# A change to a kernel

A Trainium2 kernel in raw Bass for eight cores. Each change is traced through the code before it is run; then its result is given, and at the end why.

## The inputs

The reference program's inputs, by name, type and shape, before any split over the cores:

~~~text
x: float32 [1, 1024, 128]
ctx_1024: float32 [1, 6404, 128]
g_xattn: float32 [2]
g_ffn: float32 [2]
L0_xattn_Wq: float32 [128, 128]
L0_xattn_Wk: float32 [128, 128]
L0_xattn_Wv: float32 [128, 128]
L0_xattn_gru_wih: float32 [384, 128]
L0_xattn_gru_whh: float32 [384, 128]
L0_xattn_gru_bih: float32 [384]
L0_xattn_gru_bhh: float32 [384]
L0_xattn_slot_norm_w: float32 [128]
L0_xattn_input_norm_w: float32 [128]
L0_ffn_centroids: float32 [64, 128]
L0_ffn_expert_biases: float32 [64]
L0_ffn_Ws_up: float32 [128, 64]
L0_ffn_Ws_down: float32 [64, 128]
L0_ffn_W_up: float32 [64, 128, 64]
L0_ffn_W_down: float32 [64, 64, 128]
L1_xattn_Wq: float32 [128, 1024]
L1_xattn_Wkv: float32 [128, 2048]
L1_xattn_Wo: float32 [1024, 128]
L1_xattn_ln_g: float32 [128]
L1_xattn_ln_b: float32 [128]
L1_ffn_w_router: float32 [128, 8]
L1_ffn_w_gating: float32 [128, 8]
L1_ffn_w_gate: float32 [8, 128, 512]
L1_ffn_w_up: float32 [8, 128, 512]
L1_ffn_w_down: float32 [8, 512, 128]
~~~

## The kernel

This version passes the check below. Parts that the changes do not touch are left out, as marked.

~~~python
import math
import concourse.bass as bass
from concourse import mybir
from contextlib import ExitStack
FP32 = mybir.dt.float32
BF16 = mybir.dt.bfloat16
FP16 = mybir.dt.float16
ALU = mybir.AluOpType
ACT = mybir.ActivationFunctionType
AX = mybir.AxisListType
NCORES = 8
P = 128
D = 128
# ... lines 14 to 16 left out
M = 6404
FULL = M // P
TAIL = M - FULL * P
UT = -(-M // P)
GT = 4
G = -(-UT // GT)
HEADS, DH = 16, 64
# ... lines 24 to 26 left out
HEAD_SCALE = DH ** -0.5
LIFT = 12 * math.log(2.0)
VAL_SCALE = float(2 ** 20)
# ... lines 30 to 35 left out
assert TO == P and T == INNER and CPE == GT
C_WIN, C_WSLOT, C_BIR, C_BIZ, C_BIN, C_BHR, C_BHZ, C_BHN, C_LNG, C_LNB = range(10)
# ... lines 38 to 46 left out
class Chain:
    def __init__(self, eng, sem, base=0):
        self.eng, self.sem, self.n = eng, sem, base
    def __call__(self, ins):
        self.n = self.n + 1
        ins.then_inc(self.sem, 1)
        self.eng.wait_ge(self.sem, self.n)
# ... lines 54 to 60 left out
def build(nc, a, out):
    with ExitStack() as stack:
        k = Core(nc, stack)
        k.x = k.sb("x_rows", [P, TT, D])
        k.cols = k.sb("cols_sb", [P, 10])
# ... lines 66 to 70 left out
        k.qk_scale = k.sb("q_gain_scale", [P, 1])
# ... lines 72 to 76 left out
        k.bsum = k.sb("gru_bias_sum", [P, 2])
        k.zbias_neg = k.sb("gru_z_bias_less", [P, 1])
        k.win_s = k.sb("win_scaled", [P, 1])
        k.o_bias = k.sb("ln_bias_less_gain", [P, 1])
# ... lines 81 to 87 left out
        k.norm_sems = [k.sem(f"own_norm_{n}") for n in ("root", "row", "turned", "ready", "dve")]
        k.ps = stack.enter_context(nc.psum_tensor("ps", [P, 8, 512], FP32))
        k.ld_x, k.ld_small, k.ld_slot_w, k.ld_w0 = (k.sem(f"ld_{n}") for n in ("x", "small", "slot_w", "w0"))
        with ExitStack() as l0:
            k.slots = k.sb("slots_t", [P, T], FP32, l0)
            k.rows = k.sb("ctx_rows", [P, UT, D + 1], FP32, l0)
            k.slot_w = k.sb("slot_w", [P, 9 * D], FP32, l0)
            k.lnr = k.sb("ctx_ln_r", [P, UT], FP32, l0)
            k.lnm = k.sb("ctx_ln_m", [P, UT], FP32, l0)
# ... lines 97 to 112 left out
class Joins:
# ... lines 114 to 155 left out
    def act_copy(self, act, n, odd):
# ... lines 157 to 159 left out
        scale = self.k.cols[:, C_LNG:C_LNG + 1] if self.ROUNDS[n][0] == "vo" else 1.0
# ... lines 161 to 167 left out
    def dve_copy(self, dve, n, odd):
# ... lines 169 to 171 left out
        scale = self.k.cols[:, C_LNG:C_LNG + 1] if self.ROUNDS[n][0] == "vo" else 1.0
        dve.tensor_scalar(into, product, scale, None, ALU.mult).then_inc(self.copied[n], 1)
CHUNKS = [(0, 8), (8, 20), (20, 36), (36, UT)]
R = 4
class SlotQueries:
    def __init__(self, k, scope):
# ... lines 178 to 183 left out
        self.slots_ready, self.sq_pool, self.sq_act, self.q_ps, self.ss, self.log, self.root, self.scaled, self.high, self.low = (
            k.sem(f"sq_{n}") for n in ("slots", "sq_pool", "sq_act", "q_ps", "ss", "log", "root", "scaled", "high", "low"))
    def products(self, pe, it, h, q_bank):
        pe.wait_ge(self.slots_ready, 2 * it + h + 1)
# ... lines 188 to 191 left out
    def square_first(self, pool, it):
        s = self.k.slots[:, half(0)]
        pool.wait_ge(self.slots_ready, 2 * it + 1)
        pool.tensor_tensor(self.t[0][:, half(0)], s, s, ALU.mult).then_inc(self.sq_pool, 1)
    def square_last(self, act, it):
        act.wait_ge(self.slots_ready, 2 * it + 2)
        act.activation(self.t[0][:, half(1)], self.k.slots[:, half(1)], ACT.Square).then_inc(self.sq_act, 1)
    def roots(self, act, it, ss_banks):
        for h in range(2):
# ... lines 201 to 203 left out
            act.activation(self.t[2][:, half(h)], self.t[1][:, half(h)], ACT.Exp, scale=-0.5).then_inc(self.root, 1)
    def scale(self, dve, it, h, q_bank):
        n = 2 * it + h - 1
        dve.wait_ge(self.root, n)
        dve.wait_ge(self.q_ps, n)
        dve.scalar_tensor_tensor(out=self.t[3][:, half(h)], in0=self.k.ps[:, q_bank, :], scalar=self.k.win_s[:, :],
                                 in1=self.t[2][:, half(h)], op0=ALU.mult, op1=ALU.mult).then_inc(self.scaled, 1)
    def highs(self, act, it):
        for h in range(2):
            act.wait_ge(self.scaled, 2 * it + h - 1)
            act.activation(self.qh[:, half(h)], self.t[3][:, half(h)], ACT.Copy).then_inc(self.high, 1)
    def lows(self, dve, it):
        for h in range(2):
            dve.wait_ge(self.high, 2 * it + h - 1)
# ... lines 218 to 228 stand in the diff
    POOL_ROWS = (1, 3, 6, 8, 9, 10, 11)
    def __init__(self, k, scope, q):
        self.k, self.q = k, q
        self.wqv_t = k.sb("slot_wqv_t", [P, 2 * D], FP32, scope)
        self.x_st, self.x_mv = k.sb("n0_stats", [P, TT, 6], FP32, scope), k.sb("n0_mv", [P, TT, 2], FP32, scope)
        self.x_lg, self.x_sc = (k.sb(f"n0_{n}", [P, 2, TT], FP32, scope) for n in ("log", "scale"))
        self.x_ms = k.sb("n0_mean_squares", [P, TT], FP32, scope)
        self.x_rs = k.sb("n0_rms_scale", [P, 3, TT], FP32, scope)
        self.st, self.mv = k.sb("ctx_stats", [P, UT, 6], FP32, scope), k.sb("ctx_mv", [P, UT, 2], FP32, scope)
        self.msq, self.lg, self.recips = (k.sb(f"ctx_{n}", [P, 2, UT], FP32, scope) for n in ("msq", "logs", "root_recips"))
        self.root, self.rms_v = (k.sb(f"ctx_{n}", [P, UT], FP32, scope) for n in ("root", "rms_v"))
        self.mask = k.sb("row_mask", [P, 1], FP32, scope)
        free = k.n_rows[:, :, :, :].rearrange("p t a d -> p (t a d)").bitcast(FP32)
        self.xn = free[:, 4 * INNER:5 * INNER].rearrange("p (c d) -> p c d", d=D)
        self.xr = free[:, 5 * INNER:5 * INNER + TT * D].rearrange("p (i d) -> p i d", d=D)
# ... lines 244 to 253 stand in the diff
            k.sem(f"c_{n}") for n in ("stats", "aggr", "mask", "msq", "roots", "scaled", "ln_scaled", "rows_act", "rows_pool", "turned", "pth", "ptl"))
    SMALL = ("cols", "gates", "cent_t", "bias_e", "rout_w")
    def chunk_of(self, j):
        return [lo <= j < hi for lo, hi in CHUNKS].index(True)
    def tiles_of(self, g):
        return range(GT * g, min(GT * g + GT, UT))
    def bank_of(self, g):
# ... lines 261 to 268 stand in the diff
        sp.dma_start(k.x[:, :, :], a["x"].rearrange("(i p) d -> p i d", p=P)).then_inc(k.ld_x, 16)
        body = a["ctx"][0, 0:FULL * P, :].rearrange("(p j) d -> p j d", j=FULL)
        for c, (lo, hi) in enumerate(CHUNKS):
            hi = min(hi, FULL)
            sp.dma_start(k.rows[:, lo:hi, 0:D], body[:, lo:hi, :]).then_inc(k.ld_ctx[c], 16)
            if c == 0:
                sp.dma_start(k.slot_w[:, :], a["slot_w"]).then_inc(k.ld_slot_w, 16)
                for dst, name in zip((k.cols, k.gates, k.cent, k.bias_e, k.rout), self.SMALL):
# ... lines 277 to 283 stand in the diff
        pool.tensor_copy(k.ident_h[:, :], k.ident[:, :]).then_inc(self.ident_ready, 1)
        chain(pool.memset(self.mask[:, :], 1.0))
        pool.affine_select(out=self.mask[:, :], in_=self.mask[:, :], compare_op=ALU.is_ge,
                           fill=0.0, base=TAIL - P, pattern=[[0, 1]], channel_multiplier=1).then_inc(self.mask_ready, 1)
        pool.wait_ge(self.xr_scaled, 1)
        for i in range(1, TT, 2):
            pool.tensor_scalar(self.xr[:, i, :], k.x[:, i, :], self.x_rs[:, 1, i:i + 1], self.x_rs[:, 2, i:i + 1],
                               ALU.mult, ALU.add).then_inc(self.xr_pool, 1)
        for c in range(2):
            pool.wait_ge(self.scaled, c + 1)
            for j in self.POOL_ROWS:
                if self.chunk_of(j) == c:
                    pool.tensor_scalar(k.rows[:, j, 0:D], k.rows[:, j, 0:D], self.rms_v[:, j:j + 1], 1.0,
                                       ALU.mult, ALU.mult).then_inc(self.rows_pool, 1)
            if c == 0:
# ... lines 299 to 304 stand in the diff
        dve.memset(k.mean_w[:, :], 1.0 / D)
        dve.memset(k.zero_h[:, :], 0.0)
        dve.memset(k.eps5[:, :], 1e-5)
        dve.memset(k.eps6[:, :], SLOT_EPS).then_inc(self.consts, 1)
        dve.memset(k.wvo[:, :, D], 1.0 / D)
        dve.memset(k.rows[:, :, D], VAL_SCALE)
        dve.wait_ge(k.ld_x, 16)
# ... lines 312 to 321 left out
        dve.wait_ge(k.ld_ctx[0], 16)
        self.stats(dve, 0, 4)
        dve.wait_ge(self.x_scaled, 1)
        dve.wait_ge(self.x_root, 2)
        dve.tensor_tensor(self.x_rs[:, 1, :], self.x_sc[:, 0, :], self.x_rs[:, 0, :], ALU.mult)
        dve.tensor_tensor(self.x_rs[:, 2, :], self.x_sc[:, 1, :], self.x_rs[:, 0, :], ALU.mult).then_inc(self.xr_scaled, 1)
        self.stats(dve, 4, 8)
# ... lines 329 to 335 stand in the diff
        dve.tensor_scalar(q.t[0][:, half(1)], k.ps[:, self.XR_BANK + 1, :], 1.0, None, ALU.mult).then_inc(self.xr_last, 1)
        self.stats(dve, 10, 20)
        self.squares(dve, 1)
        dve.wait_ge(self.win_ready, 1)
        for h in range(2):
            dve.wait_ge(self.q_high, h + 1)
# ... lines 342 to 348 stand in the diff
        for j in range(lo, hi):
            dve.wait_ge(self.stats_done, j + 1)
            dve.bn_aggr(self.mv[:, j, :], self.st[:, j, :]).then_inc(self.aggr_done, 1)
    def squares(self, dve, c):
        lo, hi = CHUNKS[c]
        msq, mv = self.msq, self.mv
        dve.wait_ge(self.aggr_done, hi)
        self.chain(dve.tensor_tensor(msq[:, 0, lo:hi], mv[:, lo:hi, 0], mv[:, lo:hi, 0], ALU.mult))
# ... lines 357 to 412 stand in the diff
        pe.wait_ge(self.consts, 1)
        keep_awake(k, pe, self.Q_BANK, 24)
        pe.wait_ge(self.ident_ready, 1)
        for h in range(2):
            pe.wait_ge(self.xr_act, 2 * h + 2)
            pe.wait_ge(self.xr_pool, 2 * h + 2)
            for i in range(4 * h, 4 * h + 4):
# ... lines 420 to 436 left out
    def turn(self, pe, g):
        ts = self.tiles_of(g)
# ... lines 439 to 441 left out
        for s, j in enumerate(ts):
            ins = pe.transpose(self.k.ps[:, self.bank_of(g), tile(s)], self.k.rows[:, j, 0:D], self.k.ident[:, :])
        ins.then_inc(self.turned, 1)
    def tensor_step(self, pe, j):
        if j in self.TURNS:
            self.turn(pe, self.TURNS[j])
        elif j in self.SLOTS:
            h = self.SLOTS[j]
# ... lines 450 to 453 left out
    def bank_free(self, pe, j):
        pe.wait_ge(self.low_done, 2 + sum(step < j for step in self.TURNS))
        halves_before = sum(step < j for step in self.SLOTS)
        if halves_before:
            pe.wait_ge(self.q.slots_ready, halves_before)
    def scalar(self, act):
        k, q, ps = self.k, self.q, self.k.ps
        self.act_chain = chain = Chain(act, self.a_ch)
# ... lines 462 to 478 left out
        act.wait_ge(k.ld_small, 16 * len(self.SMALL))
        act.activation(k.wqk[:, :], ps[:, self.W_BANK, 0:D], ACT.Copy, scale=k.cols[:, C_WSLOT:C_WSLOT + 1]).then_inc(self.w_copied, 1)
        self.roots(act, 0)
        act.wait_ge(self.scaled, 1)
        self.scaled_rows(act, [j for j in range(8) if j not in self.POOL_ROWS])
# ... lines 484 to 491 left out
        act.activation(k.wvi[:, :], ps[:, self.W_BANK, 0:3 * D], ACT.Copy, scale=k.cols[:, C_WIN:C_WIN + 1]).then_inc(self.w_copied, 1)
    def roots(self, act, c):
        lo, hi = CHUNKS[c]
        act.wait_ge(self.msq_ready, c + 1)
        self.act_chain(act.activation(self.lg[:, :, lo:hi], self.msq[:, :, lo:hi], ACT.Ln))
        act.activation(self.recips[:, :, lo:hi], self.lg[:, :, lo:hi], ACT.Exp, scale=-0.5)
        act.activation(self.root[:, lo:hi], self.lg[:, 0, lo:hi], ACT.Exp, scale=0.5).then_inc(self.roots_done, 1)
    def scaled_rows(self, act, js):
        for j in js:
            act.activation(self.k.rows[:, j, 0:D], self.k.rows[:, j, 0:D], ACT.Copy, scale=self.rms_v[:, j:j + 1]).then_inc(self.rows_act, 1)
    def high(self, act, g):
        ts = self.tiles_of(g)
# ... lines 504 to 509 stand in the diff
        if j - 2 in self.SLOTS:
            h = self.SLOTS[j - 2]
            act.wait_ge(self.xn_turned, h + 1)
# ... lines 513 to 522 stand in the diff
    whh = [k.slot_w[:, D * (6 + n):D * (7 + n)] for n in range(3)]
    qh, ql, e, el, t, slots_ready = sq.qh, sq.ql, sq.e, sq.el, sq.t, sq.slots_ready
    LEAD = 3
    LAST_CUT = 608
    def cut(j):
        return 0 if j < UT - 2 else LAST_CUT
    mx, nb, sums, rec = (k.sb(f"slot_{n}", [P, R, 1], FP32, scope) for n in ("mx", "nb", "sums", "rec"))
    vh, vl = (k.sb(n, [P, R, D + 1], FP16, scope) for n in ("slot_vh", "slot_vl"))
# ... lines 531 to 539 left out
    u_dve, u_act, ut_ps, ut_sb, r_ps, z_ps, n_ps, r_ready, z_ready, zh_ready, rh_ready, n_ready, g_dve, own_turned = (
        k.sem(f"sg_{n}") for n in ("u_dve", "u_act", "ut_ps", "ut_sb", "r_ps", "z_ps", "n_ps", "r", "z", "zh", "rh", "n", "dve", "own_turned"))
    joins, opening = Joins(k, scope), Opening(k, scope, sq)
    ACC = 4
    acc = [ps[:, ACC + i // 3, (D + 1) * (i % 3):(D + 1) * (i % 3) + D + 1] for i in range(TT)]
    AWAKE_OWN = 6
    AWAKE, AWAKE_GATES = 9, 10
    OWN_CUT = UT - 3
# ... lines 548 to 555 stand in the diff
                {3 + 6 * n: LN_COUNT[0] + LN_COUNT[1] + n for n in range(LN_COUNT[2])})
    def own_only(it):
        return it == LAST
    def tiles(it):
        return range(1 if own_only(it) else TT)
    def halves(it):
        return [slice(0, TO)] if own_only(it) else [half(0), half(1)]
    def gates_before(it):
# ... lines 564 to 575 left out
    def ln_row(it, j):
        return LN_ROWS[it].get(j)
    def ln_turn(it, j):
        return LN_TURNS[it].get(j)
    def ln_bank(it):
        return 5 if own_only(it) else 7
    with nc.Block() as block:
        @block.sync
        def _(sp):
            opening.load(sp, a)
# ... lines 586 to 592 left out
        def _(pe):
            opening.tensor(pe)
            for it in range(NITER):
                n0, own = it * UT, own_only(it)
                if it:
                    sq.products(pe, it, 0, 2)
                    for h in range(2):
                        sq.mean_squares(pe, it, h, h)
                    sq.products(pe, it, 1, 3)
                def scores(j):
# ... lines 603 to 605 left out
                    if not it and j % GT == 0:
                        pe.wait_ge(opening.low_done, j // GT + 1)
                    if j == 0 and it:
                        for h in range(2):
                            pe.wait_ge(sq.high, 2 * it + h - 1)
# ... lines 611 to 613 left out
                        for h in range(2):
                            pe.wait_ge(sq.low, 2 * it + h + 1)
# ... lines 616 to 618 left out
                    for h in range(2):
                        if j == 0:
                            pe.wait_ge(sq.low, h + 1)
# ... lines 622 to 668 left out
                        pe.matmul(ps[:, ACC + n, :], k.zero_h[:, 0:P], k.zero_h[:, :], start=True, stop=False, skip_group_check=True)
                if it:
                    zero_sums()
                width = halves(it)[0].stop
                def gate(bank, n, h, of_slots, first, stop):
                    lhs, rhs = (whh[n], slots) if of_slots else (wvi[:, n * D:n * D + D], t[4])
                    return pe.matmul(ps[:, bank + h, 0:width], lhs, rhs[:, halves(it)[h]], start=first, stop=stop)
                def early_gates(j):
# ... lines 677 to 682 stand in the diff
                    scores(j)
                if not it:
                    pe.wait_ge(opening.xr_copied, 1)
                    pe.wait_ge(opening.xr_last, 1)
                    pe.wait_ge(opening.w_copied, 2)
                    zero_sums()
                if own:
                    for j in range(UT + 1):
# ... lines 691 to 698 left out
                        turn_ln(ln_turn(it, j))
# ... lines 700 to 713 left out
                else:
                    for j in range(UT):
# ... lines 716 to 722 left out
                        if not it and (j in opening.TURNS or j in opening.SLOTS or ln_turn(it, j) is not None):
                            opening.bank_free(pe, j)
                            if sum(step < j for step in LN_STEPS[0]):
                                pe.wait_ge(nt_done, sum(step < j for step in LN_STEPS[0]))
                            opening.tensor_step(pe, j)
                        turn_ln(ln_turn(it, j))
# ... lines 729 to 753 left out
            pe.wait_ge(slots_ready, 2 * NITER + 1)
            pe.transpose(ps[:, 0, 0:P], slots[:, 0:TO], k.ident[:, :]).then_inc(own_turned, 1)
        @block.scalar
        def _(act):
            opening.scalar(act)
            for it in range(NITER):
                n0, own = it * UT, own_only(it)
                if it:
                    act.preload_act_table_set("natural_log_exp_and_others")
                    sq.square_last(act, it)
                    sq.roots(act, it, (0, 1))
                    sq.highs(act, it)
                def turned_ln(n):
                    if n is None:
                        return
                    act.wait_ge(nt_ps, n + 1)
                    act.activation(k.n_t[:, n, :, :], ps[:, ln_bank(it), 0:2 * P].rearrange("p (a n) -> p a n", a=2),
                                   ACT.Copy).then_inc(nt_done, 1)
                def ln_high(n):
                    if n is not None:
                        act.wait_ge(opening.ln_scaled, opening.chunk_of(n) + 1)
                        act.activation(k.n_rows[:, n, 0, :], k.rows[:, n, 0:D], ACT.Identity, bias=k.lnm[:, n:n + 1],
                                       scale=k.lnr[:, n:n + 1]).then_inc(nh_ready, 1)
# ... lines 777 to 783 left out
                def rows_high(j):
                    act.wait_ge(rec_ready, n0 + j + 1)
                    act.activation(vh[:, j % R, :], k.rows[:, j, :], ACT.Copy, scale=rec[:, j % R, :]).then_inc(vh_ready, 1)
                if own:
                    for j in range(UT + 1):
                        if j < UT:
                            exps(j)
                        if j >= 1:
                            rows_high(j - 1)
                        turned_ln(ln_turn(it, j - 3))
                    for odd in range(2):
                        joins.act_copy(act, 0, odd)
# ... lines 796 to 801 stand in the diff
                        ln_high(ln_row(it, j))
                act.preload_act_table(ACT.Sigmoid)
                if it == 0:
                    act.activation(k.tg[:, :], k.gates[:, :], ACT.Tanh)
                r, z, hn_r, n_t, u_t, z_not = t
                g0, width = gates_before(it), halves(it)[0].stop
                last = len(halves(it)) - 1
                def new(h, at):
                    act.wait_ge(rh_ready, g0 + h + 1)
                    act.activation(ps[:, GR + h, 0:width], hn_r[:, at], ACT.Tanh, bias=k.cols[:, C_BIN:C_BIN + 1]).then_inc(n_ready, 1)
# ... lines 812 to 821 left out
                for h, at in enumerate(halves(it)):
                    act.wait_ge(r_ps, g0 + h + 1)
                    act.activation(r[:, at], ps[:, GR + h, 0:width], ACT.Sigmoid, bias=k.bsum[:, 0:1]).then_inc(r_ready, 1)
# ... lines 825 to 827 left out
                    act.activation(z[:, at], ps[:, GZ + h, 0:width], ACT.Sigmoid, bias=k.bsum[:, 1:2]).then_inc(z_ready, 1)
                    if h:
                        act.activation(z_not[:, at], ps[:, GZ + h, 0:width], ACT.Sigmoid, bias=k.zbias_neg[:, :], scale=-1.0).then_inc(zn_act, 1)
# ... lines 831 to 837 left out
        def _(pool):
            opening.gpsimd(pool)
            for it in range(NITER):
                n0, own = it * UT, own_only(it)
                def ln_low(n):
# ... lines 843 to 846 left out
                    pool.wait_ge(opening.ln_scaled, opening.chunk_of(n) + 1)
                    pool.tensor_scalar(n32[:, :], k.rows[:, n, 0:D], k.lnr[:, n:n + 1], k.lnm[:, n:n + 1],
                                       ALU.mult, ALU.add).then_inc(n32_ready, 1)
                    pool.wait_ge(n32_ready, n + 1)
                    pool.wait_ge(nh_ready, n + 1)
                    pool.tensor_tensor(k.n_rows[:, n, 1, :], n32[:, :], k.n_rows[:, n, 0, :], ALU.subtract).then_inc(nl_ready, 1)
                for j in range(UT):
                    q = j % R
                    if own:
                        if j >= R:
                            pool.wait_ge(pv_done, n0 + j - R + 1)
                        if j % 2 == 0:
                            pool.wait_ge(exp_done, n0 + j + 1)
                            pool.tensor_tensor(el[:, q, 0:TO], e[:, q, 0:TO], top(e[:, q, 0:TO]), ALU.subtract).then_inc(el_pool, 1)
# ... lines 861 to 865 left out
                        pool.tensor_scalar(v32[:, :], k.rows[:, j, :], rec[:, q, :], None, ALU.mult).then_inc(v32_ready, 1)
                        pool.wait_ge(v32_ready, j + 1)
                        pool.wait_ge(vh_ready, n0 + j + 1)
                        pool.tensor_tensor(vl[:, q, :], v32[:, :], vh[:, q, :], ALU.subtract).then_inc(vl_ready, 1)
                        continue
                    pool.wait_ge(exp_done, n0 + j + 1)
                    if j >= R:
# ... lines 873 to 878 stand in the diff
                    if h == 0:
                        pool.tensor_scalar(t[5][:, at], t[1][:, at], -1.0, 1.0, ALU.mult, ALU.add).then_inc(zn_pool, 1)
                    pool.tensor_tensor(t[3][:, at], t[1][:, at], slots[:, at], ALU.mult).then_inc(zh_ready, 1)
                if not own:
                    sq.square_first(pool, it + 1)
        @block.vector
        def _(dve):
            m_chain, g_chain = Chain(dve, m_dve), Chain(dve, g_dve)
            opening.vector(dve)
            for it in range(NITER):
                n0, own = it * UT, own_only(it)
                if own:
                    dve.tensor_scalar(joins.bias[:, :], k.o_bias[:, :].to_broadcast([P, D]), 1.0, None, ALU.mult).then_inc(joins.bias_ready, 1)
                if it:
                    for h in range(2):
                        sq.scale(dve, it, h, 2 + h)
                    sq.lows(dve, it)
                def shift(j):
# ... lines 897 to 901 left out
                    dve.tensor_scalar(nb[:, q, :], mx[:, q, :], -1.0, LIFT, ALU.mult, ALU.add).then_inc(nb_ready, 1)
                def scaled(j):
                    q = j % R
                    dve.wait_ge(exp_done, n0 + j + 1)
                    if j >= R:
                        dve.wait_ge(pv_done, n0 + j - R + 1)
                    dve.reciprocal(rec[:, q, :], sums[:, q, :]).then_inc(rec_ready, 1)
                    if own:
                        if j % 2:
                            dve.tensor_tensor(el[:, q, 0:TO], e[:, q, 0:TO], top(e[:, q, 0:TO]), ALU.subtract).then_inc(el_dve, 1)
                        return
# ... lines 913 to 918 stand in the diff
                                             in1=vh[:, q, :], op0=ALU.mult, op1=ALU.subtract).then_inc(vl_ready, 1)
                def turned_ln(n):
                    if n is None:
                        return
                    dve.wait_ge(nt_ps, n + 1)
                    dve.tensor_scalar(k.n_t[:, n, :, :], ps[:, ln_bank(it), 0:2 * P].rearrange("p (a n) -> p a n", a=2),
                                      1.0, None, ALU.mult).then_inc(nt_done, 1)
                def own_rows_low(j):
# ... lines 927 to 929 left out
                    dve.scalar_tensor_tensor(out=vl[:, q, :], in0=k.rows[:, j, :], scalar=rec[:, q, :],
                                             in1=vh[:, q, :], op0=ALU.mult, op1=ALU.subtract).then_inc(vl_last, 1)
                ahead = 2 if own else 1
                for j in range(ahead):
                    shift(j)
                for j in range(UT):
                    if own:
                        scaled(j)
# ... lines 938 to 949 stand in the diff
                    own_rows_low(UT - 1)
                r, z, hn_r, zh, u_t, z_not = t
                n_t = zh
                g0, width = gates_before(it), halves(it)[0].stop
                def denominators(n):
                    if own:
                        dve.wait_ge(pv_done, n0 + UT)
# ... lines 957 to 961 left out
                    g_chain(dve.tensor_scalar(den[:, 0, of], sums_n, SLOT_EPS * VAL_SCALE, None, ALU.add))
# ... lines 963 to 985 left out
                def new_slots(h):
# ... lines 987 to 989 left out
                    dve.tensor_tensor(slots[:, at], ps[:, GR + h, 0:width], zh[:, at], ALU.add).then_inc(slots_ready, 1)
                for h, at in enumerate(halves(it)):
# ... lines 992 to 994 left out
                    g_chain(dve.scalar_tensor_tensor(out=hn_r[:, at], in0=ps[:, GH + h, 0:width],
                                                     scalar=k.cols[:, C_BHN:C_BHN + 1], in1=r[:, at],
                                                     op0=ALU.add, op1=ALU.mult))
# ... lines 998 to 1000 left out
                    dve.tensor_tensor(hn_r[:, at], ps[:, GN + h, 0:width], hn_r[:, at], ALU.add).then_inc(rh_ready, 1)
# ... lines 1002 to 1006 left out
            dve.scalar_tensor_tensor(out=k.x[:, 0, :], in0=ps[:, 0, 0:P], scalar=k.tg[:, 0:1], in1=k.x[:, 0, :],
                                     op0=ALU.mult, op1=ALU.add)
class OwnNorm:
    CHAINED = 4
    def __init__(self, k, scope, use):
# ... lines 1012 to 1014 left out
        self.mv = k.sb(f"n{use}_mv", [P, 2], FP32, scope)
        self.sc = k.sb(f"n{use}_sc", [P, 2], FP32, scope)
        self.root = k.sb(f"n{use}_root", [P, 1], FP32, scope)
        self.root_ready, self.row_ready, self.turned, self.ready, self.d_ch = k.norm_sems
    def vector(self, dve):
        chain, k, mv, sc = Chain(dve, self.d_ch, self.CHAINED * (self.use - 1)), self.k, self.mv, self.sc
        chain(dve.bn_stats(self.st[:, :], k.x[:, 0, :]))
        chain(dve.bn_aggr(mv[:, :], self.st[:, :]))
        dve.wait_ge(self.root_ready, self.use)
        chain(dve.reciprocal(sc[:, 0:1], self.root[:, :]))
        chain(dve.scalar_tensor_tensor(out=sc[:, 1:2], in0=mv[:, 0:1], scalar=-1.0, in1=sc[:, 0:1], op0=ALU.mult, op1=ALU.mult))
        dve.tensor_scalar(self.xn[:, :], k.x[:, 0, :], sc[:, 0:1], sc[:, 1:2], ALU.mult, ALU.add).then_inc(self.row_ready, 1)
# ... lines 1027 to 1031 left out
    def scalar(self, act, bank, after=ACT.Exp):
        act.wait_ge(self.d_ch, self.CHAINED * (self.use - 1) + 2)
        act.activation(self.root[:, :], self.mv[:, 1:2], ACT.Sqrt, bias=self.k.eps5[:, :]).then_inc(self.root_ready, 1)
# ... lines 1035 to 1037 left out
class FirstExperts:
    UP, TURN, Y = 0, 4, 6
    AHEAD = 4
    def __init__(self, k, scope):
        self.k = k
        self.groups = [range(c, min(c + GT, CH0)) for c in range(0, CH0, GT)]
# ... lines 1044 to 1047 left out
    def cols(self, g):
        return slice(0, len(self.groups[g]) * P)
    def up(self, pe, g):
# ... lines 1051 to 1055 left out
        out = self.k.ps[:, self.UP + g % self.AHEAD, self.cols(g)].rearrange("p (c n) -> p c n", n=P)
# ... lines 1057 to 1081 left out
    def scalar(self, act):
        ps, n = self.k.ps, len(self.groups)
        def inner(g):
# ... lines 1085 to 1087 left out
            act.activation(self.inner[:, g % 2, self.cols(g)], ps[:, self.UP + g % self.AHEAD, self.cols(g)], ACT.Silu).then_inc(self.in_ready, 1)
        def turned(g):
# ... lines 1090 to 1092 left out
            act.activation(self.ht[:, g % 2, self.cols(g)], ps[:, self.TURN + g % 2, self.cols(g)], ACT.Copy).then_inc(self.ht_ready, 1)
# ... lines 1094 to 1098 left out
    def vector(self, dve):
        for g, cs in enumerate(self.groups):
# ... lines 1101 to 1104 left out
            h, inner = (m[:, g % 2, self.cols(g)].rearrange("p (e f) -> p e f", f=F0) for m in (self.h, self.inner))
# ... lines 1106 to 1108 left out
def first_ffn(k, scope, a):
# ... lines 1110 to 1115 left out
    aff_ready, e_ready, zero, d_ch = (k.sem(f"top_{n}") for n in ("aff", "exp", "zero", "dve"))
    NORM_BANK, AFF_BANK = 6, 7
    aff = ps[:, AFF_BANK, 0:E0]
    with nc.Block() as block:
# ... lines 1120 to 1133 left out
        def _(act):
            norm.scalar(act, NORM_BANK, ACT.Silu)
            act.wait_ge(d_ch, 1)
# ... lines 1137 to 1140 left out
        def _(dve):
            norm.vector(dve)
            chain = Chain(dve, d_ch)
            dve.wait_ge(aff_ready, 1)
            chain(dve.tensor_tensor(biased[:, :], aff, k.bias_e[:, :], ALU.add))
# ... lines 1146 to 1149 left out
            chain(dve.scalar_tensor_tensor(out=x.cw[:, 0:E0], in0=sig[:, :], scalar=1.0, in1=rest[:, :], op0=ALU.add, op1=ALU.mult))
            chain(dve.tensor_reduce(total[:, 0:1], x.cw[:, 0:E0], AX.X, ALU.add))
            dve.wait_ge(zero, 1)
            chain(dve.tensor_scalar(x.cw[:, E0:E0 + 1], total[:, 0:1], 2e-8, None, ALU.add))
# ... lines 1154 to 1156 left out
            dve.scalar_tensor_tensor(out=k.x[:, 0, :], in0=ps[:, x.Y, 0:D], scalar=total[:, 1:2], in1=k.x[:, 0, :],
                                     op0=ALU.mult, op1=ALU.add)
class SecondExperts:
# ... lines 1160 to 1196 left out
    def vector(self, dve):
# ... lines 1198 to 1204 left out
        def summed(e):
# ... lines 1206 to 1210 left out
            return dve.scalar_tensor_tensor(out=k.x[:, 0, :], in0=k.ps[:, self.Y + e % 2, 0:D], scalar=self.cw[:, e:e + 1],
                                            in1=k.x[:, 0, :], op0=ALU.mult, op1=ALU.add).then_inc(self.summed, 1)
# ... lines 1213 to 1217 left out
def second_ffn(k, scope, out):
# ... lines 1219 to 1226 left out
    lg_ready, x_ready, e_ready, d_ch, out_done = (k.sem(f"soft_{n}") for n in ("lg", "x", "exp", "dve", "out"))
    NORM_BANK, LOGIT_BANK = 6, 7
    lg = ps[:, LOGIT_BANK, 0:2 * E1].rearrange("p (g e) -> p g e", g=2)
    with nc.Block() as block:
# ... lines 1231 to 1246 left out
        def _(dve):
            norm.vector(dve)
            chain = Chain(dve, d_ch)
            dve.wait_ge(lg_ready, 1)
            chain(dve.tensor_reduce(mx[:, :], lg, AX.X, ALU.max))
            dve.tensor_tensor(logit[:, :, :], lg, mx[:, :].unsqueeze(2).to_broadcast([P, 2, E1]),
                              ALU.subtract).then_inc(x_ready, 1)
            dve.wait_ge(e_ready, 1)
            chain(dve.tensor_reduce(total[:, 0, :], prob[:, :, :], AX.X, ALU.add))
# ... lines 1256 to 1259 left out
            chain(dve.tensor_reduce(cs[:, 0:1], prod[:, :], AX.X, ALU.add))
            chain(dve.tensor_scalar(cs[:, 0:1], cs[:, 0:1], 1e-9, None, ALU.add))
# ... lines 1262 to 1270 left out
def cross_attention(k, scope):
# ... lines 1272 to 1277 left out
    runmax = k.sb("run_max", [P, HEADS, G], FP32, scope)
# ... lines 1279 to 1304 left out
    MAXIMA = [[(h, g) for h in hs for g in range(G)] for hs in HEAD_GROUPS]
# ... lines 1306 to 1324 left out
    side_ready, side_free, kz_ready, qh_ready, ql_ready, o_copied, o_done, y_ch, d_ch = (
        k.sem(f"x_{n}") for n in ("side_ready", "side_free", "kz", "qh", "ql", "o_copied", "o_done", "y", "dve"))
    NORM_BANK, Q_BANK = 7, 0
    with nc.Block() as block:
        @block.tensor
        def _(pe):
# ... lines 1331 to 1338 left out
            def side(use):
# ... lines 1340 to 1343 left out
                if kind == "max":
                    h, g = MAXIMA[n][m]
                    q = q0h[:, tile(h)]
                    lo, hi = g * GT, min(g * GT + GT, FULL)
                    ins = pe.matmul(o[:, 0:(hi - lo) * P].rearrange("p (t n) -> p t n", n=P), q, k.n_t[:, lo:hi, 0, :],
                                    start=True, stop=True)
                    if g == G - 1:
                        at = (hi - lo) * P
                        ins = pe.matmul(o[:, at:at + TAIL], q, k.n_t[:, FULL, 0, P - TAIL:P], start=True, stop=True)
# ... lines 1353 to 1408 left out
        def _(act):
            norm.scalar(act, NORM_BANK)
            for n in range(NG):
                act.wait_ge(qk_ps, n + 1)
                for dst, done in ((q0h, q0h_done), (q0, q0_done)):
                    act.activation(dst[:, cols_of(n)], ps[:, Q_BANK + n, 0:width(n)], ACT.Copy, scale=k.qk_scale[:, :]).then_inc(done, 1)
# ... lines 1415 to 1437 left out
        def _(pool):
            for u in range(STEPS):
                if not is_dve(u):
# ... lines 1441 to 1444 left out
                    pool.tensor_tensor(el[:, q, 0:w], e[:, q, 0:w], top(e[:, q, 0:w]), ALU.subtract).then_inc(pool_low, 1)
        @block.vector
        def _(dve):
            chain, y_chain = Chain(dve, d_ch), Chain(dve, y_ch)
            norm.vector(dve)
            def low_exps(u):
                if u < STEPS and is_dve(u):
# ... lines 1452 to 1455 left out
                    dve.tensor_tensor(el[:, q, 0:w], e[:, q, 0:w], top(e[:, q, 0:w]), ALU.subtract).then_inc(dve_low, 1)
            def side(use):
# ... lines 1458 to 1460 left out
                if kind == "max":
                    h, g = MAXIMA[n][m]
                    keys = (FULL - g * GT) * P + TAIL if g == G - 1 else GT * P
                    dve.tensor_reduce(runmax[:, h, g:g + 1], ps[:, bank(use), 0:keys], AX.X, ALU.max).then_inc(side_free, 1)
                elif kind == "shift":
                    dve.wait_ge(q0_done, n + 1)
                    dve.tensor_tensor(q2[:, 0:w], q0[:, cols_of(n)], ps[:, bank(use), 0:w], ALU.subtract).then_inc(side_free, 1)
                else:
# ... lines 1469 to 1471 left out
                    for i, h in enumerate(hs):
                        y_chain(dve.scalar_tensor_tensor(out=k.o_const[:, :], in0=o[:, i, 0:D], scalar=o_rec[:, h:h + 1],
                                                         in1=k.o_const[:, :], op0=ALU.mult, op1=ALU.add))
                    dve.sem_inc(side_free, 1)
            def spread(n):
# ... lines 1477 to 1479 left out
                dve.tensor_scalar(kz[:, hs, :], cmax[:, hs].unsqueeze(2).to_broadcast([P, len(HEAD_GROUPS[n]), D]),
                                  -LIFT, 1.0 / D, ALU.add, ALU.mult).then_inc(kz_ready, 1)
            def low(n):
                dve.wait_ge(qh_ready, n + 1)
                w = width(n)
                dve.tensor_tensor(ql[:, n % 2, 0:w], q2[:, 0:w], qh[:, n % 2, 0:w], ALU.subtract).then_inc(ql_ready, 1)
# ... lines 1486 to 1502 left out
            dve.scalar_tensor_tensor(out=k.x[:, 0, :], in0=k.o_const[:, :], scalar=k.tg[:, 2:3], in1=k.x[:, 0, :],
                                     op0=ALU.mult, op1=ALU.add)
def kernel(**inputs):
# ... lines 1506 to 1514 left out
    arrays = {
        "ctx": np.ascontiguousarray(a["ctx_1024"]),
        "cols": np.ascontiguousarray(np.stack(
# ... lines 1518 to 1549 left out
~~~

## The check

Each version is built for the chip and then run in the instruction-level simulator with its race detector on. The run must end, and the outputs must be finite and agree with the reference within bounds. A version can fail by a data race, a semaphore race, a deadlock, NaN or inf, wrong values, a read of memory that it has not written, or a refusal by the build. The simulator fills memory that was never written with NaN and refuses most reads of bytes that still belong to an earlier tile.

## Change 1, to the kernel above

~~~diff
--- before.py
+++ after.py
@@ -218,11 +218,11 @@
             dve.tensor_tensor(self.ql[:, half(h)], self.t[3][:, half(h)], self.qh[:, half(h)], ALU.subtract).then_inc(self.low, 1)
 class Opening:
     HEAD = {0: 2, 1: 7}
-    TURNS = {0: 2, 4: 3, 8: 4, **{13 + 4 * n: 5 + n for n in range(G - 5)}}
-    SLOTS = {3: 0, 7: 1}
-    STATS = {**{n: (20 + 2 * n, 22 + 2 * n) for n in range(8)}, **{12 + n: (36 + 2 * n, min(38 + 2 * n, UT)) for n in range(8)}}
-    SQUARES, ROOTS, SCALES = {7: 2, 19: 3}, {8: 2, 20: 3}, {9: 2, 21: 3}
-    LN_SCALES = {1: 0, 5: 1, 10: 2, 22: 3}
+    TURNS = {0: 2, 5: 3, **{9 + 4 * n: 4 + n for n in range(G - 4)}}
+    SLOTS = {3: 0, 44: 1}
+    STATS = {**{n: (20 + 3 * n, min(23 + 3 * n, 36)) for n in range(6)}, **{8 + n: (36 + n, 37 + n) for n in range(UT - 36)}}
+    SQUARES, ROOTS, SCALES = {5: 2, 20: 3}, {6: 2, 21: 3}, {7: 2, 22: 3}
+    LN_SCALES = {1: 0, 3: 1, 9: 2, 24: 3}
     SMALL_STEP = 2
     BANK = 7
     XR_BANK, W_BANK, Q_BANK = 4, 6, 0
@@ -244,10 +244,10 @@
         k.ld_ctx = [k.sem(f"ld_ctx{c}") for c in range(len(CHUNKS))]
         (self.consts, self.ident_ready, self.x_stats, self.x_aggr, self.x_root, self.x_scaled, self.xn_ready, self.xn_turned, self.ms_ready,
          self.xr_scaled, self.xr_act, self.xr_pool, self.xr_turned, self.xr_copied, self.xr_last, self.q_ps, self.q_high, self.win_ready,
-         self.d_ch, self.a_ch, self.p_ch) = (
+         self.small_ready, self.d_ch, self.a_ch, self.p_ch) = (
             k.sem(n) for n in ("consts", "ident", "x_stats", "x_aggr", "x_root", "x_scaled", "xn_ready", "xn_turned", "ms_ready",
                                "xr_scaled", "xr_act", "xr_pool", "xr_turned", "xr_copied", "xr_last", "pro_q_ps", "pro_q_high", "win_ready",
-                               "pro_dve", "pro_act", "pro_pool"))
+                               "small", "pro_dve", "pro_act", "pro_pool"))
         self.w_turned, self.wt_ready, self.w_ps, self.w_copied = (k.sem(f"sw_{n}") for n in ("turned", "wt", "ps", "copied"))
         (self.stats_done, self.aggr_done, self.mask_ready, self.msq_ready, self.roots_done, self.scaled, self.ln_scaled, self.rows_act, self.rows_pool,
          self.turned, self.high_done, self.low_done) = (
@@ -261,8 +261,8 @@
         return self.HEAD.get(g, self.BANK)
     def rows_at(self, j):
         for step, g in self.TURNS.items():
-            if g >= 3 and j in (step - 3, step - 2):
-                return self.tiles_of(g)[2 * (j - step + 3):2 * (j - step + 3) + 2]
+            if g >= 3 and 0 <= j - step + GT < len(self.tiles_of(g)):
+                return self.tiles_of(g)[j - step + GT:j - step + GT + 1]
         return ()
     def load(self, sp, a):
         k = self.k
@@ -277,7 +277,8 @@
                     sp.dma_start(dst[:, :], a[name]).then_inc(k.ld_small, 16)
         sp.dma_start(k.rows[:, FULL, 0:D], a["ctx"][0, M - P:M, :]).then_inc(k.ld_ctx[-1], 16)
     def gpsimd(self, pool):
-        k, chain = self.k, Chain(pool, self.p_ch)
+        k = self.k
+        self.pool_chain = chain = Chain(pool, self.p_ch)
         chain(pool.memset(k.ident[:, :], 0.0))
         chain(pool.affine_select(out=k.ident[:, :], in_=k.ident[:, :], compare_op=ALU.not_equal, fill=1.0,
                                  base=0, pattern=[[-1, P]], channel_multiplier=1))
@@ -299,6 +300,24 @@
                 for i in range(TT):
                     pool.tensor_scalar(self.xn[:, i, :], k.x[:, i, :], self.x_sc[:, 0, i:i + 1], self.x_sc[:, 1, i:i + 1],
                                        ALU.mult, ALU.add).then_inc(self.xn_ready, 1)
+    def gpsimd_step(self, pool, j):
+        if j in self.SQUARES:
+            self.squares_beside(pool, self.SQUARES[j])
+        if j in self.SCALES:
+            self.scales(pool, self.pool_chain, self.SCALES[j])
+        if j in self.LN_SCALES:
+            self.ln_scales(pool, self.LN_SCALES[j])
+        if j == self.SMALL_STEP:
+            pool.wait_ge(self.k.ld_small, 16 * len(self.SMALL))
+            self.small(pool)
+    def squares_beside(self, pool, c):
+        lo, hi = CHUNKS[c]
+        msq, mv = self.msq, self.mv
+        pool.wait_ge(self.aggr_done, hi)
+        pool.tensor_scalar(msq[:, 1, lo:hi], mv[:, lo:hi, 1], 1e-5, None, ALU.add)
+        self.pool_chain(pool.tensor_tensor(msq[:, 0, lo:hi], mv[:, lo:hi, 0], mv[:, lo:hi, 0], ALU.mult))
+        self.pool_chain(pool.tensor_tensor(msq[:, 0, lo:hi], msq[:, 0, lo:hi], mv[:, lo:hi, 1], ALU.add))
+        pool.tensor_scalar(msq[:, 0, lo:hi], msq[:, 0, lo:hi], 1e-6, None, ALU.add).then_inc(self.msq_ready, 1)
     def vector(self, dve):
         k, q, chain = self.k, self.q, Chain(dve, self.d_ch)
         self.chain = chain
@@ -329,7 +348,7 @@
         self.squares(dve, 0)
         dve.wait_ge(k.ld_small, 16 * len(self.SMALL))
         dve.tensor_scalar(k.win_s[:, :], k.cols[:, C_WIN:C_WIN + 1], SLOT_SCALE, None, ALU.mult).then_inc(self.win_ready, 1)
-        self.scales(dve, 0)
+        self.scales(dve, chain, 0)
         dve.wait_ge(k.ld_ctx[1], 16)
         self.stats(dve, 8, 10)
         dve.wait_ge(self.xr_turned, 2)
@@ -342,7 +361,7 @@
             dve.scalar_tensor_tensor(out=q.ql[:, half(h)], in0=k.ps[:, self.Q_BANK + h, :], scalar=k.win_s[:, :],
                                      in1=q.qh[:, half(h)], op0=ALU.mult, op1=ALU.subtract).then_inc(q.low, 1)
         self.low(dve, 0)
-        self.scales(dve, 1)
+        self.scales(dve, chain, 1)
     def stats(self, dve, lo, hi):
         for j in range(lo, hi):
             dve.bn_stats(self.st[:, j, :], self.k.rows[:, j, 0:D]).then_inc(self.stats_done, 1)
@@ -357,56 +376,51 @@
         dve.tensor_scalar(msq[:, 1, lo:hi], mv[:, lo:hi, 1], 1e-5, None, ALU.add)
         dve.scalar_tensor_tensor(out=msq[:, 0, lo:hi], in0=msq[:, 0, lo:hi], scalar=1e-6, in1=mv[:, lo:hi, 1],
                                  op0=ALU.add, op1=ALU.add).then_inc(self.msq_ready, 1)
-    def scales(self, dve, c):
+    def scales(self, eng, chain, c):
         lo, hi = CHUNKS[c]
-        dve.wait_ge(self.roots_done, c + 1)
+        eng.wait_ge(self.roots_done, c + 1)
         if hi == UT:
-            dve.wait_ge(self.mask_ready, 1)
-            self.chain(dve.tensor_tensor(self.recips[:, 0, FULL:UT], self.recips[:, 0, FULL:UT], self.mask[:, :], ALU.mult))
-        dve.tensor_scalar(self.rms_v[:, lo:hi], self.recips[:, 0, lo:hi], VAL_SCALE, None, ALU.mult).then_inc(self.scaled, 1)
-    def ln_scales(self, dve, c):
+            eng.wait_ge(self.mask_ready, 1)
+            chain(eng.tensor_tensor(self.recips[:, 0, FULL:UT], self.recips[:, 0, FULL:UT], self.mask[:, :], ALU.mult))
+        eng.tensor_scalar(self.rms_v[:, lo:hi], self.recips[:, 0, lo:hi], VAL_SCALE, None, ALU.mult).then_inc(self.scaled, 1)
+    def ln_scales(self, pool, c):
         k, (lo, hi) = self.k, CHUNKS[c]
-        dve.scalar_tensor_tensor(out=k.lnr[:, lo:hi], in0=self.recips[:, 1, lo:hi], scalar=1.0 / VAL_SCALE,
-                                 in1=self.root[:, lo:hi], op0=ALU.mult, op1=ALU.mult)
-        self.chain(dve.tensor_tensor(k.lnm[:, lo:hi], self.mv[:, lo:hi, 0], self.recips[:, 1, lo:hi], ALU.mult))
-        ins = dve.tensor_scalar(k.lnm[:, lo:hi], k.lnm[:, lo:hi], -1.0, 1.0, ALU.mult, ALU.add)
+        pool.wait_ge(self.roots_done, c + 1)
+        pool.tensor_scalar(k.lnr[:, lo:hi], self.recips[:, 1, lo:hi], 1.0 / VAL_SCALE, None, ALU.mult)
+        self.pool_chain(pool.tensor_tensor(k.lnm[:, lo:hi], self.mv[:, lo:hi, 0], self.recips[:, 1, lo:hi], ALU.mult))
+        ins = pool.tensor_tensor(k.lnr[:, lo:hi], k.lnr[:, lo:hi], self.root[:, lo:hi], ALU.mult)
         if hi == UT:
-            self.chain(ins)
-            for v in (k.lnr[:, FULL:UT], k.lnm[:, FULL:UT], k.rows[:, FULL, D:D + 1]):
-                ins = dve.tensor_tensor(v, v, self.mask[:, :], ALU.mult)
+            self.pool_chain(ins)
+            for v in (k.lnr[:, FULL:UT], k.rows[:, FULL, D:D + 1]):
+                pool.tensor_tensor(v, v, self.mask[:, :], ALU.mult)
+        ins = pool.tensor_scalar(k.lnm[:, lo:hi], k.lnm[:, lo:hi], -1.0, 1.0, ALU.mult, ALU.add)
+        if hi == UT:
+            self.pool_chain(ins)
+            ins = pool.tensor_tensor(k.lnm[:, FULL:UT], k.lnm[:, FULL:UT], self.mask[:, :], ALU.mult)
         ins.then_inc(self.ln_scaled, 1)
-    def small(self, dve):
+    def small(self, pool):
         k = self.k
-        self.chain(dve.tensor_tensor(k.bsum[:, :], k.cols[:, C_BIR:C_BIZ + 1], k.cols[:, C_BHR:C_BHZ + 1], ALU.add))
-        dve.tensor_scalar(k.qk_scale[:, :], k.cols[:, C_LNG:C_LNG + 1], HEAD_SCALE, None, ALU.mult)
-        self.chain(dve.tensor_tensor(k.o_bias[:, :], k.cols[:, C_LNB:C_LNB + 1], k.cols[:, C_LNG:C_LNG + 1], ALU.subtract))
-        dve.tensor_scalar(k.zbias_neg[:, :], k.bsum[:, 1:2], -1.0, None, ALU.mult)
+        pool.tensor_scalar(k.qk_scale[:, :], k.cols[:, C_LNG:C_LNG + 1], HEAD_SCALE, None, ALU.mult)
+        self.pool_chain(pool.tensor_tensor(k.bsum[:, :], k.cols[:, C_BIR:C_BIZ + 1], k.cols[:, C_BHR:C_BHZ + 1], ALU.add))
+        pool.tensor_tensor(k.o_bias[:, :], k.cols[:, C_LNB:C_LNB + 1], k.cols[:, C_LNG:C_LNG + 1], ALU.subtract)
+        pool.tensor_scalar(k.zbias_neg[:, :], k.bsum[:, 1:2], -1.0, None, ALU.mult).then_inc(self.small_ready, 1)
     def low(self, dve, g):
         ts = self.tiles_of(g)
         at = slice(P * ts[0], P * (ts[-1] + 1))
         dve.wait_ge(self.high_done, g + 1)
         dve.scalar_tensor_tensor(out=self.k.ptl[:, at], in0=self.k.ps[:, self.bank_of(g), 0:len(ts) * P], scalar=1.0 / VAL_SCALE,
                                  in1=self.k.pth[:, at], op0=ALU.mult, op1=ALU.subtract).then_inc(self.low_done, 1)
-    def vector_shifted(self, dve, j):
+    def vector_gap(self, dve, j):
         if j == 0:
             self.low(dve, 1)
         elif j - 3 in self.TURNS:
             self.low(dve, self.TURNS[j - 3])
-    def vector_step(self, dve, j):
         if j in self.STATS:
             lo, hi = self.STATS[j]
             c = self.chunk_of(lo)
             if lo == CHUNKS[c][0]:
                 dve.wait_ge(self.k.ld_ctx[c], 16 * (1 + (c == len(CHUNKS) - 1)))
             self.stats(dve, lo, hi)
-        if j in self.SQUARES:
-            self.squares(dve, self.SQUARES[j])
-        if j in self.SCALES:
-            self.scales(dve, self.SCALES[j])
-        if j in self.LN_SCALES:
-            self.ln_scales(dve, self.LN_SCALES[j])
-        if j == self.SMALL_STEP:
-            self.small(dve)
     def tensor(self, pe):
         k, q, ps = self.k, self.q, self.k.ps
         w = k.slot_w
@@ -504,6 +518,11 @@
         act.wait_ge(self.turned, g + 1)
         act.activation(self.k.pth[:, P * ts[0]:P * (ts[-1] + 1)], self.k.ps[:, self.bank_of(g), 0:len(ts) * P], ACT.Copy,
                        scale=1.0 / VAL_SCALE).then_inc(self.high_done, 1)
+    def scalar_gap(self, act, j):
+        js = self.rows_at(j)
+        if js:
+            act.wait_ge(self.scaled, self.chunk_of(js[0]) + 1)
+            self.scaled_rows(act, js)
     def scalar_step(self, act, j):
         if j - 2 in self.TURNS:
             self.high(act, self.TURNS[j - 2])
@@ -513,10 +532,9 @@
             act.activation(self.k.slots[:, half(h)], self.k.ps[:, self.BANK, :], ACT.Copy).then_inc(self.q.slots_ready, 1)
         if j in self.ROOTS:
             self.roots(act, self.ROOTS[j])
-        js = self.rows_at(j)
-        if js:
-            act.wait_ge(self.scaled, self.chunk_of(js[0]) + 1)
-            self.scaled_rows(act, js)
+        if j == max(self.LN_SCALES) + 1:
+            act.wait_ge(self.ln_scaled, len(CHUNKS))
+            act.wait_ge(self.small_ready, 1)
 def slot_attention(k, scope, sq, a):
     nc, ps, slots = k.nc, k.ps, k.slots
     wvi = k.wvi
@@ -548,8 +566,8 @@
     GR, GZ, GN, GH = 0, 2, 4, 6
     GATES_BESIDE = {UT - 2: (GZ, 1), UT - 1: (GR, 0)}
     LAST = NITER - 1
-    LN_EARLY = 10
-    LN_ROWS = ({32 + 2 * n - 2: n for n in range(LN_EARLY)}, {UT * n // (UT - LN_EARLY): LN_EARLY + n for n in range(UT - LN_EARLY)}, {})
+    LN_EARLY = 20
+    LN_ROWS = ({10 + 2 * n: n for n in range(LN_EARLY)}, {UT * n // (UT - LN_EARLY): LN_EARLY + n for n in range(UT - LN_EARLY)}, {})
     LN_STEPS = ([], [s for s in range(5, 48)])
     LN_COUNT = (len(LN_STEPS[0]), len(LN_STEPS[1]), UT - len(LN_STEPS[0]) - len(LN_STEPS[1]))
     LN_TURNS = ({s: n for n, s in enumerate(LN_STEPS[0])}, {s: LN_COUNT[0] + n for n, s in enumerate(LN_STEPS[1])},
@@ -677,6 +695,8 @@
                     if j in GATES_BESIDE:
                         bank, n = GATES_BESIDE[j]
                         pe.wait_ge(exp_done, n0 + j + 1)
+                        if not it:
+                            pe.wait_ge(sq.slots_ready, 2)
                         for h in range(len(halves(it))):
                             gate(bank, n, h, True, True, False)
                 for j in range(LEAD):
@@ -796,6 +816,8 @@
                 else:
                     for j in range(UT):
                         exps(j)
+                        if not it:
+                            opening.scalar_gap(act, j)
                         rows_high(j)
                         if not it:
                             opening.scalar_step(act, j)
@@ -873,6 +895,8 @@
                         pool.wait_ge(pv_done, n0 + j - R + 1)
                     at = slice(cut(j), T)
                     pool.tensor_tensor(el[:, q, at], e[:, q, at], top(e[:, q, at]), ALU.subtract).then_inc(el_ready, 1)
+                    if not it:
+                        opening.gpsimd_step(pool, j)
                     ln_low(ln_row(it, j))
                 for h, at in enumerate(halves(it)):
                     pool.wait_ge(z_ready, gates_before(it) + h + 1)
@@ -913,6 +937,9 @@
                     if cut(j):
                         at = slice(0, cut(j))
                         dve.tensor_tensor(el[:, q, at], e[:, q, at], top(e[:, q, at]), ALU.subtract)
+                    if not it:
+                        opening.vector_gap(dve, j)
+                    turned_ln(ln_turn(it, j - 2))
                     dve.wait_ge(rec_ready, n0 + j + 1)
                     dve.wait_ge(vh_ready, n0 + j + 1)
                     dve.scalar_tensor_tensor(out=vl[:, q, :], in0=k.rows[:, j, :], scalar=rec[:, q, :],
@@ -938,12 +965,7 @@
                     if j + ahead < UT:
                         shift(j + ahead)
                     if not own:
-                        if not it:
-                            opening.vector_shifted(dve, j)
-                        turned_ln(ln_turn(it, j - 2))
                         scaled(j)
-                        if not it:
-                            opening.vector_step(dve, j)
                     elif j > OWN_CUT:
                         own_rows_low(j - 1)
                 if own:
~~~

### Trace

1. The diff, in order.
- Tables: TURNS, SLOTS, STATS, SQUARES, ROOTS, SCALES and LN_SCALES get new step numbers.
- Semaphores: `small_ready` is added.
- `rows_at` gives one tile per step over four steps before a turn.
- `gpsimd` keeps `pool_chain`. New `gpsimd_step` and `squares_beside` put msq, rms_v, lnr, lnm and the small constants on Pool.
- `vector`: `scales(dve, chain, 0/1)`.
- `scales`, `ln_scales` and `small` are rewritten for Pool.
- `vector_gap` replaces `vector_shifted` and `vector_step`.
- `scalar_gap` takes the row scaling, and `scalar_step` gains waits on `ln_scaled` and `small_ready`.
- LN_EARLY goes 10 to 20, with LN_ROWS from step 10.
- `early_gates` gets a wait on `slots_ready` 2.
- Act loop: gap between `exps(j)` and `rows_high(j)`.
- Pool loop: step after `el_ready`.
- DVE: the gap and `turned_ln` move inside `scaled(j)`.

2. Constants. M = 6404, so FULL = 50, TAIL = 4, UT = 51, G = 13. CHUNKS are (0,8), (8,20), (20,36), (36,51).

3. TURNS and rows. TURNS = {0:2, 5:3, 9:4, 13:5, ..., 41:12}. `rows_at` for step 5 gives j = 1..4, tiles 12..15. For step 13 it gives j = 9..12, tiles 20..23. For step 41 it gives j = 37..39, tiles 48..50. Tiles 0..11 are scaled by the opening and POOL_ROWS. Every tile is scaled once, before its turn.

4. Are the transposed keys in time? `scores(12)` needs `low_done` 4. Group 3 is turned at PE step 5, copied high at Act step 7, and its low comes at DVE gap 8 (`j - 3 in self.TURNS`). With LEAD = 3, scores(12) falls at about PE step 9 (that call is left out). DVE gap 8 needs only `exp_done` 9, so no cycle shows there. For `bank_free` at step 5, low_done 2+1 = 3 is met by low(2) at DVE gap 3.

5. Pool arithmetic. In `squares_beside`, msq[:,0] is written, chained, added to, chained, then finished with `.then_inc(self.msq_ready, 1)`. Each dependent read follows a chain wait, as the Trainium skill's GPSIMD page asks when a Pool instruction may read another core's output. Operands are SBUF with mult and add, legal on Pool. In `ln_scales`, lnr is written before the chained lnm product; each core takes Pool instructions in order, so the wait covers lnr as well. For hi == UT, `self.pool_chain(ins)` stands before the masked lnr, and again before the masked lnm. The column rows[:, 50, D] was set by a DVE memset far ahead of the DVE increments that Pool has waited on.

6. Two engines incrementing `scaled` and `msq_ready`: can their increments swap? DVE gives 1 and 2. Pool passes `pool.wait_ge(self.scaled, c + 1)` for c = 1 before its loop. Roots 1 lies behind msq_ready 2, so both DVE increments precede any of Pool's. No ambiguity.

7. `small`: Act waits `small_ready` at step max(LN_SCALES)+1 = 25, before the sigmoids that read bsum and zbias_neg. DVE reads o_bias in the last iteration, behind later Act increments. Covered.

8. Chunk 2 through its stages. STATS keys 0..5 cover 20-23, 23-26, ..., 35-36. The opening leaves `aggr_done` at 20, and gap 5 brings it to 36. Pool step 5 waits `aggr_done` 36. Act step 6 waits `msq_ready` 3. DVE gap 5 needs `exp_done` 6, which Act issues at its trip 5, before scalar_step(6). Pool step 7 then does scales, and Act gap 9 waits `scaled` 3. This chunk runs.

9. Chunk 3, the same way. `{8 + n: (36 + n, 37 + n) for n in range(UT - 36)}` has n = 0..14, so keys are 8..22. Gap 8 does tile 36, gap 20 tile 48, gap 21 tile 49, gap 22 tile 50. `aggr_done` is therefore 49 after gap 20, 50 after gap 21 and 51 only after gap 22. `SQUARES` has 20:3, and `squares_beside` does `pool.wait_ge(self.aggr_done, hi)` with hi = 51. So Pool at step 20 waits on DVE gap 22. Can DVE get there with Pool held?

10. DVE side. `scaled(22)` opens with `dve.wait_ge(exp_done, n0 + j + 1)`, i.e. 23, ahead of `opening.vector_gap(dve, j)`. The exponentials come from Act's `exps(j)`, whose body is left out; the transcendental is Act work and `exps` is called only in its loop. The Act order is exps(21), scalar_gap(21), rows_high(21), scalar_step(21), then exps(22). `ROOTS` has 21:3, so scalar_step(21) executes `act.wait_ge(self.msq_ready, c + 1)` = 4.

11. `msq_ready` reaches 4 only at the end of Pool's squares_beside(3): the opening gave 1 and 2, Pool step 5 gave 3. The cycle is:
- Act before exps(22) waits msq_ready 4 from Pool.
- Pool at step 20 waits aggr_done 51 from DVE.
- DVE before gap 22 waits exp_done 23 from Act.

Could another increment break it? `aggr_done` is incremented only in `stats`, whose visible calls total 20 + 16 + 15 = 51, with the last one in gap 22. Nothing else supplies tile 50. The old order had the last stats at step 19 followed by squares(3) on DVE itself, so no such loop existed.

12. Remaining places. SLOTS 44:1 makes Act write half 1 of slots at step 46, while `early_gates` waits slots_ready 2 at j = 49 and 50; that is in order. Gap `turned_ln(j - 2)` is empty in iteration 0, because LN_STEPS[0] is empty. `ln_high(0)` at step 10 needs ln_scaled 1, given at Pool step 1. Tiles 0..19 of n_rows are now written from step 10; xn and xr use float32 words from 4*INNER on, which is tile 32 onward. Whether omitted lines place anything in tiles 0..19 cannot be seen.

13. Weighing. The three-way wait of step 11 holds on every schedule, since each engine takes its queue in order, and it lies in iteration 0. The only earlier possible fault is the unseen use of n_rows, which no printed line supports. The forecast is a deadlock around step 21 of the first iteration: Act on msq_ready 4, Pool on aggr_done 51, DVE on exp_done 23.

Verdict before the run: it deadlocks (chance of passing: 3 in 100).

### Result

The version deadlocked.

~~~text
DeadlockException: Deadlock detected!
simulate(): machine quiescent with 28 timeline(s) still parked — deadlock:
  core 0 I-5043: parked on SemWait { wait: SyncWait { sync_type: semaphore, id: 201, ant_name: Some("c_msq"), wait_mode: sem_ge_imm, wait_value: Some(4), wait_reg: None }, receive_overhead_ns: 8 }
  core 0 I-6106: parked on SemWait { wait: SyncWait { sync_type: semaphore, id: 199, ant_name: Some("c_aggr"), wait_mode: sem_ge_imm, wait_value: Some(51), wait_reg: None }, receive_overhead_ns: 35 }
  core 0 I-71: parked on SemWait { wait: SyncWait { sync_type: semaphore, id: 159, ant_name: Some("join_sum_ps"), wait_mode: sem_ge_imm, wait_value: Some(1), wait_reg: None }, receive_overhead_ns: 0 }
  core 0 I-7524: parked on SemWait { wait: SyncWait { sync_type: semaphore, id: 121, ant_name: Some("sm_exp"), wait_mode: sem_ge_imm, wait_value: Some(23), wait_reg: None }, receive_overhead_ns: 11 }
[cut]
~~~

## Trying a fix

Step 11 found this: the printed waits are c_msq 4, c_aggr 51 and sm_exp 23, its three-engine cycle; the list is cut after them and join_sum_ps. Chunk 3's squares and roots must follow stats gap 22, and its scales must precede Act gap 25.

~~~diff
--- before.py
+++ after.py
@@ -222,5 +222,5 @@
     SLOTS = {3: 0, 44: 1}
     STATS = {**{n: (20 + 3 * n, min(23 + 3 * n, 36)) for n in range(6)}, **{8 + n: (36 + n, 37 + n) for n in range(UT - 36)}}
-    SQUARES, ROOTS, SCALES = {5: 2, 20: 3}, {6: 2, 21: 3}, {7: 2, 22: 3}
+    SQUARES, ROOTS, SCALES = {5: 2, 22: 3}, {6: 2, 23: 3}, {7: 2, 24: 3}
     LN_SCALES = {1: 0, 3: 1, 9: 2, 24: 3}
     SMALL_STEP = 2
~~~

Pool now waits for aggr_done 51 at step 22, when Act has already issued exps(22) and DVE can reach its gap. Act asks for msq_ready 4 at step 23. Pool scales at step 24, before Act gap 25 needs scaled 4; ln_scales stays at 24 behind it. The remaining risk is a race or a late SLOTS step that the deadlock hid, perhaps through left-out lines on n_rows or the banks. The printed orders look sound. Chance of passing: 80 in 100.

The patched version passed the check.

The run confirms that the cycle is gone in the simulator; the patched version was not run on a chip. The patch cures the fault. It gives up two steps of slack before Act gap 25. "must follow stats gap 22" is too strict. For this cycle the move of `ROOTS` past `exps(22)` decides: with `ROOTS` left at 21, Act would still stop before `exps(22)`, while by the printed waits `SQUARES` left at 20 would only hold Pool until DVE gap 22. Stats that finish by gap 20 would mend it too. The variant with `ROOTS` moved and `SQUARES` left at 20 was not run. The mention of left-out lines names a risk, not a ground for the patch.

## Why change 1 failed

The rule comes from the code: each engine meets its waits in written order, so a wait must not stand ahead of work that its own producer needs. Before the change DVE ran chunk 3's last stats and then its squares at step 19, ahead of Act's roots at step 20. The change put the last stats at gap 22, behind `exps(22)`, but Act's roots at step 21, ahead of it; Pool's squares only pass that wait on. A chip would hang too (not run): the Trainium skill's page on hangs names an unsatisfiable set of semaphore waits as a cause.

The trace in hindsight. The forecast was right, and steps 9 to 11 decided it. Step 10 rested on the left-out body of `exps`; the parked `sm_exp` wait supports it. Step 4 is wrong that DVE gap 8 "needs only `exp_done` 9": `scaled(8)` also waits `pv_done` 5, and the low of group 3 waits `high_done` 4; the verdict does not turn on it. Step 4 also placed `scores(12)` at "about PE step 9" from a left-out call, and step 12 left the use of tiles 0..19 of `n_rows` open. The pass of the patched version, which keeps both, shows no fault there in the simulator and settles nothing about the chip.

To carry over. When a stage of a software-scheduled chain moves to another step or another engine, compare the step that makes its last input with the step that waits for it, and check whether the later producer step itself needs the waiting engines.
